# Output projection of the self-attention split into two half-contraction steps and respread, with layer norm and x1 transposes, over the scheduled work order

A Trainium2 kernel in raw Bass, reviewed for correctness before it was run.

## The reference

~~~python
import numpy as np
import jax
import jax.numpy as jnp
def _softmax(x, axis=-1):
    return jax.nn.softmax(x, axis=axis)
def _gelu(x):
    return jax.nn.gelu(x, approximate=True)
def _silu(x):
    return jax.nn.silu(x)
def _sigmoid(x):
    return jax.nn.sigmoid(x)
def _layernorm(x, axis=-1, eps=1e-05):
    m = jnp.mean(x, axis=axis, keepdims=True)
    v = jnp.var(x, axis=axis, keepdims=True)
    return (x - m) / jnp.sqrt(v + eps)
def _scatter_add(tgt, idx, src, axis=0):
    return tgt.at[idx].add(src)
def _segment_sum(src, seg, n):
    return jax.ops.segment_sum(src, seg, n)
kernel_name = 'mk_decoder_postln_d1_seqx_r8_eb2bc0'
def setup_inputs(seed: int=0):
    np.random.seed(seed)
    _w = jnp.asarray
    def _rec_inputs():
        import jax
        import jax.numpy as jnp
        _rk = jax.random.key(seed)
        x = -0.0005207 + 1.001 * jax.random.normal(jax.random.fold_in(_rk, 1), (2, 256, 512), jnp.float32)
        _lenS = 256 - jax.random.randint(jax.random.fold_in(_rk, 7), (2,), 0, max(1, 256 // 4) + 1, jnp.int32)
        _lenS2 = 512 - jax.random.randint(jax.random.fold_in(_rk, 8), (2,), 0, max(1, 512 // 4) + 1, jnp.int32)
        _ctx_4096P = jax.random.normal(jax.random.fold_in(_rk, 11), (2, 16, 512), jnp.float32)
        _ctx_4096c = jax.random.dirichlet(jax.random.fold_in(_rk, 511), 0.3 * jnp.ones((16,), jnp.float32), (2, 512))
        _ctx_4096t = jnp.einsum('bsk,bkd->bsd', _ctx_4096c, _ctx_4096P)
        _ctx_4096t = _ctx_4096t * jax.lax.rsqrt(jnp.mean(jnp.square(_ctx_4096t)) + 1e-12) * 0.953939
        ctx_4096 = -0.00010331 + 0.999899 * (_ctx_4096t + 0.3 * jax.random.normal(jax.random.fold_in(_rk, 611), (2, 512, 512), jnp.float32))
        return (x, ctx_4096)
    x, ctx_4096 = _rec_inputs()
    def _L0_attn_setup():
        import jax, jax.numpy as jnp
        import numpy as np
        import math
        HIDDEN = 512
        NUM_HEADS = 32
        HEAD_DIM = HIDDEN // NUM_HEADS
        SCALE = 1.0 / HEAD_DIM
        def _alibi_slopes(n_heads: int) -> np.ndarray:
            cp2 = 2 ** math.floor(math.log2(n_heads))
            base = 2 ** (-2 ** (-(math.log2(cp2) - 3)))
            slopes = base ** np.arange(1, cp2 + 1, dtype=np.float32)
            if cp2 != n_heads:
                extra_base = 2 ** (-2 ** (-(math.log2(2 * cp2) - 3)))
                n_rem = min(cp2, n_heads - cp2)
                extra = extra_base ** np.arange(1, 1 + 2 * n_rem, 2, dtype=np.float32)
                slopes = np.concatenate([slopes, extra])
            return slopes.astype(np.float32)
        key = jax.random.key(seed)
        k1, k2, k3, k4, k5 = jax.random.split(key, 5)
        B, S = (2, 256)
        return {'hidden_states': jax.random.normal(k1, (B, S, HIDDEN), dtype=jnp.float32), 'w_attn': jax.random.normal(k2, (HIDDEN, 3 * HIDDEN), dtype=jnp.float32) * 0.02, 'b_attn': jnp.zeros((3 * HIDDEN,), dtype=jnp.float32), 'w_proj': jax.random.normal(k3, (HIDDEN, HIDDEN), dtype=jnp.float32) * 0.02, 'b_proj': jnp.zeros((HIDDEN,), dtype=jnp.float32)}
    _L0_attn_all = _L0_attn_setup()
    _L0_attn_in = {k: v for k, v in _L0_attn_all.items() if k in ('w_attn', 'b_attn', 'w_proj', 'b_proj')}
    del _L0_attn_all
    def _L0_xattn_setup():
        import jax, jax.numpy as jnp
        import numpy as np
        HEADS = 32
        KV_HEADS = 8
        HEAD_DIM = 128
        EPS = 1e-06
        def rms_norm(x, w):
            var = jnp.mean(jnp.square(x.astype(jnp.float32)), axis=-1, keepdims=True)
            return (x.astype(jnp.float32) * jax.lax.rsqrt(var + EPS)).astype(x.dtype) * w
        key = jax.random.key(seed)
        ks = jax.random.split(key, 6)
        bsz, n_lat, seq, hidden = (8, 64, 512, 512)
        return {'latents': jax.random.normal(ks[0], (bsz, n_lat, hidden), jnp.float32), 'context': jax.random.normal(ks[1], (bsz, seq, hidden), jnp.float32), 'Wq': jax.random.normal(ks[2], (hidden, HEADS * HEAD_DIM), jnp.float32) * 0.02, 'Wk': jax.random.normal(ks[3], (hidden, KV_HEADS * HEAD_DIM), jnp.float32) * 0.02, 'Wv': jax.random.normal(ks[4], (hidden, KV_HEADS * HEAD_DIM), jnp.float32) * 0.02, 'Wo': jax.random.normal(ks[5], (HEADS * HEAD_DIM, hidden), jnp.float32) * 0.02, 'q_norm_w': jnp.ones((HEAD_DIM,), jnp.float32), 'k_norm_w': jnp.ones((HEAD_DIM,), jnp.float32)}
    _L0_xattn_all = _L0_xattn_setup()
    _L0_xattn_in = {k: v for k, v in _L0_xattn_all.items() if k in ('Wq', 'Wk', 'Wv', 'Wo', 'q_norm_w', 'k_norm_w')}
    del _L0_xattn_all
    def _L0_ffn_setup():
        import jax, jax.numpy as jnp
        import numpy as np
        B, L, H, Dh, M = (4, 256, 16, 32, 128)
        D = H * Dh
        key = jax.random.key(seed)
        kx, ku, kd, kp = jax.random.split(key, 4)
        x = jax.random.normal(kx, (B, L, D), dtype=jnp.float32)
        up = jax.random.normal(ku, (H, Dh, M), dtype=jnp.float32)
        down = jax.random.normal(kd, (H, M, Dh), dtype=jnp.float32)
        perm = jax.random.permutation(kp, D)
        return {'x': x, 'up': up, 'down': down, 'perm': perm}
    _L0_ffn_all = _L0_ffn_setup()
    _L0_ffn_in = {k: v for k, v in _L0_ffn_all.items() if k in ('up', 'down', 'perm')}
    del _L0_ffn_all
    return {'x': x, 'ctx_4096': ctx_4096, 'L0_attn_w_attn': _L0_attn_in['w_attn'], 'L0_attn_b_attn': _L0_attn_in['b_attn'], 'L0_attn_w_proj': _L0_attn_in['w_proj'], 'L0_attn_b_proj': _L0_attn_in['b_proj'], 'L0_xattn_Wq': _L0_xattn_in['Wq'], 'L0_xattn_Wk': _L0_xattn_in['Wk'], 'L0_xattn_Wv': _L0_xattn_in['Wv'], 'L0_xattn_Wo': _L0_xattn_in['Wo'], 'L0_xattn_q_norm_w': _L0_xattn_in['q_norm_w'], 'L0_xattn_k_norm_w': _L0_xattn_in['k_norm_w'], 'L0_ffn_up': _L0_ffn_in['up'], 'L0_ffn_down': _L0_ffn_in['down'], 'L0_ffn_perm': _L0_ffn_in['perm']}
def reference(x, ctx_4096, L0_attn_w_attn, L0_attn_b_attn, L0_attn_w_proj, L0_attn_b_proj, L0_xattn_Wq, L0_xattn_Wk, L0_xattn_Wv, L0_xattn_Wo, L0_xattn_q_norm_w, L0_xattn_k_norm_w, L0_ffn_up, L0_ffn_down, L0_ffn_perm):
    import jax
    import jax.numpy as jnp
    def _L0_attn_ref(hidden_states, w_attn, b_attn, w_proj, b_proj):
        import jax, jax.numpy as jnp
        import numpy as np
        import math
        HIDDEN = 512
        NUM_HEADS = 32
        HEAD_DIM = HIDDEN // NUM_HEADS
        SCALE = 1.0 / HEAD_DIM
        def _alibi_slopes(n_heads: int) -> np.ndarray:
            cp2 = 2 ** math.floor(math.log2(n_heads))
            base = 2 ** (-2 ** (-(math.log2(cp2) - 3)))
            slopes = base ** np.arange(1, cp2 + 1, dtype=np.float32)
            if cp2 != n_heads:
                extra_base = 2 ** (-2 ** (-(math.log2(2 * cp2) - 3)))
                n_rem = min(cp2, n_heads - cp2)
                extra = extra_base ** np.arange(1, 1 + 2 * n_rem, 2, dtype=np.float32)
                slopes = np.concatenate([slopes, extra])
            return slopes.astype(np.float32)
        B, S, _ = hidden_states.shape
        H, D = (NUM_HEADS, HEAD_DIM)
        qkv = hidden_states @ w_attn + b_attn
        q, k, v = jnp.split(qkv, 3, axis=-1)
        q = q.reshape(B, S, H, D)
        k = k.reshape(B, S, H, D)
        v = v.reshape(B, S, H, D)
        scores = jnp.einsum('bqhd,bkhd->bhqk', q, k) * SCALE
        slopes = jnp.asarray(_alibi_slopes(H))
        pos = jnp.arange(S)
        rel = pos[None, :] - pos[:, None]
        bias = slopes[:, None, None] * rel[None, :, :]
        causal = rel <= 0
        scores = jnp.where(causal[None, None], scores + bias[None], -jnp.inf)
        attn = jax.nn.softmax(scores, axis=-1)
        out = jnp.einsum('bhqk,bkhd->bqhd', attn, v).reshape(B, S, HIDDEN)
        return out @ w_proj + b_proj
    def _L0_xattn_ref(latents, context, Wq, Wk, Wv, Wo, q_norm_w, k_norm_w):
        import jax, jax.numpy as jnp
        import numpy as np
        HEADS = 32
        KV_HEADS = 8
        HEAD_DIM = 128
        EPS = 1e-06
        def rms_norm(x, w):
            var = jnp.mean(jnp.square(x.astype(jnp.float32)), axis=-1, keepdims=True)
            return (x.astype(jnp.float32) * jax.lax.rsqrt(var + EPS)).astype(x.dtype) * w
        bsz, q_len, hidden = latents.shape
        kv = jnp.concatenate([context, latents], axis=1)
        kv_len = kv.shape[1]
        groups = HEADS // KV_HEADS
        q = (latents @ Wq).reshape(bsz, q_len, HEADS, HEAD_DIM).transpose(0, 2, 1, 3)
        k = (kv @ Wk).reshape(bsz, kv_len, KV_HEADS, HEAD_DIM).transpose(0, 2, 1, 3)
        v = (kv @ Wv).reshape(bsz, kv_len, KV_HEADS, HEAD_DIM).transpose(0, 2, 1, 3)
        q = rms_norm(q, q_norm_w)
        k = rms_norm(k, k_norm_w)
        qg = q.reshape(bsz, KV_HEADS, groups, q_len, HEAD_DIM)
        scale = 1.0 / np.sqrt(HEAD_DIM)
        scores = jnp.einsum('bhgqd,bhkd->bhgqk', qg, k) * scale
        probs = jax.nn.softmax(scores.astype(jnp.float32), axis=-1).astype(q.dtype)
        out = jnp.einsum('bhgqk,bhkd->bhgqd', probs, v)
        out = out.reshape(bsz, HEADS, q_len, HEAD_DIM).transpose(0, 2, 1, 3)
        out = out.reshape(bsz, q_len, HEADS * HEAD_DIM)
        return out @ Wo
    def _L0_ffn_ref(x, up, down, perm):
        import jax, jax.numpy as jnp
        import numpy as np
        B, L, H, Dh, M = (4, 256, 16, 32, 128)
        D = H * Dh
        b, l, Dm = x.shape
        h, d = (up.shape[0], up.shape[1])
        unperm = jnp.argsort(perm)
        t = x.reshape(b * l, Dm)
        t = t[:, perm]
        t = t.reshape(b * l, h, d)
        t = jnp.einsum('bhd,hdm->bhm', t, up)
        t = jax.nn.gelu(t, approximate=False)
        t = jnp.einsum('bhm,hmd->bhd', t, down)
        t = t.reshape(b * l, h * d)
        t = t[:, unperm]
        out = t.reshape(b, l, Dm)
        return out
    x = _layernorm(x + _L0_attn_ref(x, L0_attn_w_attn, L0_attn_b_attn, L0_attn_w_proj, L0_attn_b_proj), axis=-1)
    x = _layernorm(x + _L0_xattn_ref(x, ctx_4096, L0_xattn_Wq, L0_xattn_Wk, L0_xattn_Wv, L0_xattn_Wo, L0_xattn_q_norm_w, L0_xattn_k_norm_w), axis=-1)
    x = _layernorm(x + _L0_ffn_ref(x, L0_ffn_up, L0_ffn_down, L0_ffn_perm), axis=-1)
    return x
_drawn_inputs = setup_inputs
def setup_inputs(seed=0):
    import zlib
    import numpy as np
    out = dict(_drawn_inputs(seed))
    spreads = {'L0_attn_b_attn': (0.0, 0.1),
     'L0_attn_b_proj': (0.0, 0.1),
     'L0_xattn_q_norm_w': (1.0, 0.6),
     'L0_xattn_k_norm_w': (1.0, 0.6)}
    factors = {}
    for name, (base, spread) in spreads.items():
        noise = np.random.default_rng([zlib.crc32(name.encode()), seed]).standard_normal(out[name].shape)
        drawn = base * np.exp(spread * noise) if base else spread * noise
        out[name] = jnp.asarray(drawn.astype(out[name].dtype))
    for name, factor in factors.items():
        out[name] = (out[name] * factor).astype(out[name].dtype)
    return out
~~~

## The kernel before

This version passed the check below.

Parts that the change does not touch are left out, as marked.

~~~python
from contextlib import ExitStack
import concourse.bass as bass
from concourse import mybir
P = 128
ALU = mybir.AluOpType
ACT = mybir.ActivationFunctionType
AX = mybir.AxisListType
F32 = mybir.dt.float32
F32R = mybir.dt.float32r
I32 = mybir.dt.int32
B, S, D = 2, 256, 512
TOK = B * S
TT = TOK // P
KT = D // P
C = 512
CT = C // P
LN_EPS = 1e-5
SA_HEADS, SA_DIM = 32, 16
SA_SCALE = 1.0 / SA_DIM
SLOPES = [2.0 ** (-(h + 1) / 4) for h in range(SA_HEADS)]
MASKED = -1e36
XH, KVH, HD = 32, 8, 128
GRP = XH // KVH
KEYS = C + S
KTL = KEYS // P
HALF = KEYS // 2
X_SCALE = float(HD) ** -0.5
RMS_EPS = 1e-6
FH, FD, FM = 16, 32, 128
HPT = P // FD
def three_passes(nc, out, a_hi, a_lo, b_hi, b_lo, first, last):
    nc.tensor.matmul(out, a_hi, b_hi, start=first, stop=False)
    nc.tensor.matmul(out, a_hi, b_lo, start=False, stop=False)
# ... lines 34 to 36 left out
class Tensors:
    def __init__(self, nc, ctx):
        self.nc, self.ctx = nc, ctx
    def sb(self, name, shape, dt=F32):
        return self.ctx.enter_context(self.nc.sbuf_tensor(name, shape, dt))
    def sem(self, name):
        return self.ctx.enter_context(self.nc.semaphore(name))
HB = SA_HEADS * B
PER_TILE = P // SA_DIM
LT = S // P
ROWS = B * (CT + LT)
PARTS = 8
QUAD = 4
QUADS = [(b, m, odd) for b in range(B) for m in range(KT) for odd in range(2)]
NQ = len(QUADS)
def order_of_work():
    order = [("S", 0), ("W", 5), ("V", 0), ("E", (0, 0)), ("V", 1), ("E", (0, 1)), ("V", 2), ("E", (0, 2)), ("CT", 0), ("CX", 0), ("V", 3),
             ("E", (0, 3)), ("R", (0, 0)), ("W", 6), ("R", (0, 1))]
    q = 0
    def parts(count):
        nonlocal q
        for _ in range(count):
            n, r = divmod(q, PARTS)
            if r in (1, 3) and n >= 1:
                order.append(("KT", (n - 1, r // 2)))
            if r == 5 and n + 1 < B * CT:
                order.append(("CT", n + 1))
            order.append(("part", (n, r)))
            if r in (1, 3) and n >= 1:
                order.append(("KX", (n - 1, r // 2)))
            if r == 5 and n + 1 < B * CT:
                order.append(("CX", n + 1))
            q += 1
    for c in range(NQ):
        more, pair, mid = c + 1 < NQ, c % 2 == 0 and c >= 2, c - NQ // 2
        if more:
            order.append(("S", c + 1))
        if pair:
            order.append(("PV", c // 2 - 1))
        for i in range(QUAD):
            if mid == 0 and i == 1:
                parts(q % 2)
                order += [("Y", 0), ("Y", 1)]
            elif mid == 0 and i >= 2:
                order.append(("LN", i - 2))
                parts(1)
            elif mid == 1 and i < 2:
                order.append(("X1", i))
                parts(1)
            elif mid == 1:
                parts(1)
                order.append(("XT", i - 2))
            else:
                parts(1)
            if more:
                order.append(("E", (c + 1, i)))
            if pair and i == 0:
                order.append(("A", c // 2 - 1))
            if i == 3 and more:
                order.append(("R", (c + 1, 0)))
            order.append(("T", (c, i)))
        if c < NQ - 4:
            parts(1)
        if c == 3:
            order.append(("W", 7))
        if more:
            order.append(("R", (c + 1, 1)))
        if c == NQ - 2:
            order.append(("W", 8))
    parts(q % 2)
    order += [("PV", NQ // 2 - 1), ("A", NQ // 2 - 1), ("Q", 0), ("Y", 2), ("Y", 3), ("LN", 2)]
    parts(2)
    order += [("X1", 2), ("LN", 3), ("Q", 1), ("X1", 3)]
    parts(max(0, (B * CT + 2) * PARTS - q))
    order += [("XT", 2), ("XT", 3)]
    parts(ROWS * PARTS - 2 - q)
    order.append(("Q", 2))
    parts(4)
    order.append(("Q", 3))
    parts(3)
    assert q == ROWS * PARTS + 5
    return order
def self_attention_and_keys(nc, d, k):
    with ExitStack() as ctx:
        t = Tensors(nc, ctx)
        xT_hi, xT_lo = k.x1_hi, k.x1_lo
        w_raw = k.wq_raw
        w_hi = t.sb("w_hi", [P, 4, KT, D], F32R)
        w_lo = t.sb("w_lo", [P, 4, KT, D], F32R)
        SLOT = (0, 1, 2, 3, 0, 1, 2)
        ON_VECTOR, ON_POOL = (0, 1, 2, 4, 6, 8), (3, 5, 7)
        kT_odd = t.sb("kT_odd", [P, KT, TOK])
        padded = [v[:].rearrange("p t (g e) -> p t g e", e=2 * SA_DIM) for v in (k.q_sq, k.q)]
        NCOLS = 3 * KT + 2
        col_rows = t.sb("col_rows", [NCOLS, P])
        cols = t.sb("cols", [P, NCOLS])
        nw = t.sb("nw", [P, 1])
        even = t.sb("even", [P, 1])
        odd = t.sb("odd", [P, 1])
        even_bias = t.sb("even_bias", [P, KT])
        minus_half = k.minus_half
        c_raw, rel = k.k_raw0[:, 0:D], k.k_raw0[:, D:D + S]
        bias = t.sb("alibi", [P, QUAD, S])
        s_sb = t.sb("s_self", [P, 2, QUAD, 3 * P])
# ... lines 141 to 168 left out
        xt_ps, xt_hi, xt_lo = t.sem("xt_ps"), t.sem("xt_hi"), t.sem("xt_lo")
        w_his, w_los, late_los = t.sem("w_his"), t.sem("w_los"), t.sem("late_los")
        col_ps, col_out, nw_made = t.sem("col_ps"), t.sem("col_out"), t.sem("nw_made")
        qk_ps, q_out, k_out = t.sem("qk_ps"), t.sem("q_out"), t.sem("k_out")
        k_odd_out = t.sem("k_odd_out")
        v_ps, v_out = t.sem("v_ps"), t.sem("v_out")
        bias_made = t.sem("alibi_made")
        s_ps, s_half, s_out = t.sem("s_ps_self"), t.sem("s_half_self"), t.sem("s_out_self")
        p_made, rinv_made, norm_made = t.sem("p_made_self"), t.sem("rinv_made_self"), t.sem("norm_made_self")
        pt_ps, pt_out, o_ps = t.sem("pt_ps_self"), t.sem("pt_out_self"), t.sem("o_ps_self")
        at_hi, at_lo = t.sem("at_hi_self"), t.sem("at_lo_self")
        xb_made = t.sem("xb_made")
        y_ps, y_sum, y_stats, y_mv = t.sem("y_ps1"), t.sem("y_sum1"), t.sem("y_stats1"), t.sem("y_mv1")
        var_made, rstd_made, x1_made = t.sem("var_made1"), t.sem("rstd_made1"), t.sem("x1_made")
        x1t_ps, x1t_hi, x1t_lo = t.sem("x1t_ps"), t.sem("x1t_hi"), t.sem("x1t_lo")
        c_in = t.sem("c_in")
        ct_ps, ct_hi, ct_lo = t.sem("ct_ps"), t.sem("ct_hi"), t.sem("ct_lo")
        g_ps = t.sem("group_ps")
        kg_out, ksq_made, kss_made, kms_made = t.sem("kg_out"), t.sem("ksq_made"), t.sem("kss_made"), t.sem("kms_made")
        kinv_made, knrm_made = t.sem("kinv_made"), t.sem("knrm_made")
        vg_out = t.sem("vg_out")
        kt_ps, kt_out = t.sem("kt_ps"), t.sem("kt_out")
        q_ps, q_rows_out, ss_part = t.sem("q_ps_cross"), t.sem("q_rows_out"), t.sem("ss_part1")
        k_store, v_store = t.sem("k_store"), t.sem("v_store")
        block = ctx.enter_context(nc.Block())
        ORDER = order_of_work()
        GH = KVH // 2
        RING, GROUPS = (4, 7), (5, 6)
        before = {4: ("V", 0), 7: ("V", 3), 5: ("V", 1), 6: ("V", 2)}
        place = {}
        for what, a in ORDER:
            if what in ("T", "PV", "CT", "KT", "XT"):
                at = RING[sum(1 for e in place if e[0] in ("T", "PV", "CT", "KT", "XT")) % 2]
            elif what == "Y" or what == "part" and a[1] % 2 == 0 and a[0] < ROWS:
                at = GROUPS[sum(1 for e in place if e[0] in ("Y", "part")) % 2]
            else:
                continue
            place[what, a] = at, before[at]
            before[at] = what, a
        def bank_of(what, a):
            if what == "part":
                a = (a[0], a[1] - a[1] % 2)
            return place[what, a][0]
        def tokens(j):
            return slice(j * P, (j + 1) * P)
        def rows_of(n):
            b, j = (n % B, n // B) if n < B * CT else ((n - B * CT) // LT, CT + (n - B * CT) % LT)
            return b * KTL + j
        def split_of(p, i):
            if p < 7:
                return w_hi[:, SLOT[p], i, :], w_lo[:, SLOT[p], i, :]
            if p == 7:
                return k.wq_hi[:, i, :], k.wq_lo[:, i, :]
            return first_wq_hi[:, i, :], first_wq_lo[:, i, :]
        @block.sync
        def _(sp):
            def load_weights(p):
                name, g = (("w_attn", 0), ("w_attn", 1), ("w_attn", 2), ("Wk", 0), ("Wk", 1), ("Wv", 0), ("Wv", 1),
                           ("w_proj", 0), ("Wq", 0))[p]
                for i in range(KT):
                    if p > 0 and p - 1 in ON_VECTOR:
                        sp.wait_ge(w_los, KT * ON_VECTOR.index(p - 1) + i + 1)
                    elif p > 0:
                        sp.wait_ge(late_los, KT * ON_POOL.index(p - 1) + i + 1)
                    sp.dma_start(w_raw[:, i, :], d[name][i * P:(i + 1) * P, g * D:(g + 1) * D]).then_inc(w_in[i], 16)
            def load_context(n):
                if n >= 1:
                    sp.wait_ge(ct_ps, n)
                sp.dma_start(c_raw, d["ctx"][n % 2, n // 2 * P:(n // 2 + 1) * P, :]).then_inc(c_in, 16)
            for i in range(TT):
                sp.dma_start(x[:, i, :], d["x"].rearrange("b s d -> (b s) d")[tokens(i), :]).then_inc(x_in[i], 16)
            load_weights(0)
            sp.dma_start(col_rows[0:3 * KT, :], d["b_attn"].rearrange("(m p) -> m p", p=P)).then_inc(bias_in, 16)
            sp.dma_start(col_rows[3 * KT:3 * KT + 1, :], d["q_norm"].rearrange("(a n) -> a n", a=1)).then_inc(bias_in, 16)
            sp.dma_start(col_rows[3 * KT + 1:NCOLS, :], d["k_norm"].rearrange("(a n) -> a n", a=1)).then_inc(bias_in, 16)
            load_weights(1)
# ... lines 245 to 251 left out
            k_view = k.kT_dram.rearrange("h p (n e) -> p h n e", e=P)
            for n in range(ROWS):
                if n + 2 < B * CT:
                    load_context(n + 2)
# ... lines 256 to 262 left out
                sp.dma_start(k_view[:, :, rows_of(n), :], kT_st[:]).then_inc(k_store, 16)
            sp.wait_ge(v_store, 16 * ROWS)
            sp.wait_ge(k_store, 16 * ROWS)
            sp.dma_start(k.k_raw0[:], k.kT_dram[0, :, 0:KEYS]).then_inc(k.k_in[0], 16)
        @block.gpsimd
        def _(pool):
# ... lines 269 to 279 left out
            def late_lo(p):
                for i in range(KT):
                    pool.wait_ge(w_his, KT * p + i + 1)
                    hi, lo = split_of(p, i)
                    nc.gpsimd.tensor_tensor(lo, w_raw[:, i, :], f32(hi), ALU.subtract).then_inc(late_los, 1)
            def alibi(c, i):
                b, m, odds = QUADS[c]
# ... lines 287 to 290 left out
                nc.gpsimd.tensor_scalar(bias[:, i, :], rel, -SLOPES[h], 1.0, ALU.mult, ALU.mult).then_inc(bias_made, 1)
            def normalise(c, half):
                pool.wait_ge(rinv_made, 2 * c + half + 1)
                for i in (2 * half, 2 * half + 1):
                    nc.gpsimd.tensor_scalar(s_sb[:, c % 2, i, 0:P], s_sb[:, c % 2, i, 0:P], rinv[:, c % 2, i, 0:1], 1.0,
                                            ALU.mult, ALU.mult).then_inc(norm_made, 1)
# ... lines 297 to 306 left out
            for what, a in ORDER:
                if what == "W" and a == 7:
                    late_lo(a)
                elif what == "R":
                    c, half = a
                    normalise(c, half)
                    if c + 1 < NQ:
                        alibi(c + 1, 2 * half)
                        alibi(c + 1, 2 * half + 1)
                elif what == "part":
                    n, r = a
                    if r in (3, 5) and n < ROWS:
                        g = r // 2 - 1
                        w = slice(GH * g, GH * (g + 1))
                        pool.wait_ge(kms_made, 2 * n + g + 1)
                        nc.gpsimd.tensor_tensor(k_inv[:, w], k_ms[:, w], minus_half[:, w], ALU.pow).then_inc(kinv_made, 1)
                elif what == "LN":
                    pool.wait_ge(var_made, a + 1)
                    nc.gpsimd.tensor_tensor(rstd[:, a:a + 1], var[:, a:a + 1], minus_half[:, 0:1], ALU.pow)\
                        .then_inc(rstd_made, 1)
        @block.scalar
        def _(act):
# ... lines 329 to 331 left out
            def context_hi(n):
                act.wait_ge(ct_ps, n + 1)
                nc.scalar.activation(cT_hi[:, n % 2, :, :], bank[:, bank_of("CT", n), :].rearrange("p (k t) -> p k t", k=KT),
                                     ACT.Copy).then_inc(ct_hi, 1)
            def exponentials(c, i):
# ... lines 337 to 342 left out
            def attention_hi(n):
                b, m, _ = QUADS[2 * n]
                act.wait_ge(o_ps, n + 1)
                nc.scalar.activation(xT_hi[:, m, b * S:(b + 1) * S], bank[:, bank_of("PV", n), 0:S], ACT.Identity,
                                     bias=cols[:, 2 * KT + m:2 * KT + m + 1]).then_inc(at_hi, 1)
            def keys_transposed(n, g):
# ... lines 349 to 351 left out
                nc.scalar.activation(kT_st[:, GH * g:GH * (g + 1), :].rearrange("p h e -> p (h e)"),
                                     bank[:, bank_of("KT", (n, g)), :], ACT.Copy, scale=nw[:]).then_inc(kt_out, 1)
            def part(n, r):
                if r in (2, 4) and n < ROWS:
                    g = r // 2 - 1
                    w = slice(GH * g, GH * (g + 1))
# ... lines 358 to 360 left out
                    nc.scalar.activation(k_rows[:, w, :].rearrange("p h e -> p (h e)"),
                                         bank[:, bank_of("part", (n, 2 * g)), :], ACT.Copy).then_inc(kg_out, 1)
                    act.wait_ge(kg_out, 2 * n + g + 1)
                    if 2 * n + g >= 1:
# ... lines 365 to 391 left out
            for what, a in ORDER:
# ... lines 393 to 405 left out
                elif what == "W":
# ... lines 407 to 410 left out
                    if a == 8:
                        act.wait_ge(s_ps, QUAD * NQ)
                    for i in range(KT):
                        weights_hi(a, i)
# ... lines 415 to 418 left out
                elif what == "XT":
                    act.wait_ge(x1t_ps, a + 1)
                    nc.scalar.activation(xT_hi[:, :, tokens(a)],
                                         bank[:, bank_of("XT", a), :].rearrange("p (k t) -> p k t", k=KT), ACT.Copy)\
                        .then_inc(x1t_hi, 1)
                elif what == "Q":
# ... lines 425 to 427 left out
        def _(dve):
# ... lines 429 to 439 left out
            def context_lo(n):
                dve.wait_ge(ct_hi, n + 1)
                nc.vector.tensor_tensor(cT_lo[:, n % 2, :, :], bank[:, bank_of("CT", n), :].rearrange("p (k t) -> p k t", k=KT),
                                        f32(cT_hi[:, n % 2, :, :]), ALU.subtract).then_inc(ct_lo, 1)
            def softmax_shift(c, i):
                dve.wait_ge(s_ps, QUAD * c + i + 1)
                dve.wait_ge(bias_made, QUAD * c + i + 1)
                for qt, (a, e, rel0) in enumerate(((0, P, P), (P, 3 * P, 0))):
                    nc.vector.tensor_tensor_reduce(out=s_sb[:, c % 2, i, a:e], in0=bank[:, i, a:e],
# ... lines 449 to 451 left out
                        .then_inc(s_out if qt else s_half, 1)
            def reciprocals(c, half):
                dve.wait_ge(p_made, 2 * QUAD * c + QUAD * (half + 1))
                w = slice(2 * half, 2 * half + 2)
                nc.vector.reciprocal(rinv[:, c % 2, w, :], rsum[:, c % 2, w, :]).then_inc(rinv_made, 1)
            def take_transposed(c, i):
                if c == 0 and i == 0:
                    dve.wait_ge(xb_made, TT)
                dve.wait_ge(pt_ps, QUAD * c + i + 1)
                nc.vector.tensor_copy(pT[:, c % 2, i, :], bank[:, bank_of("T", (c, i)), 0:3 * P]).then_inc(pt_out, 1)
            def attention_lo(n):
                b, m, _ = QUADS[2 * n]
                w = slice(b * S, (b + 1) * S)
                dve.wait_ge(at_hi, n + 1)
                nc.vector.scalar_tensor_tensor(out=xT_lo[:, m, w], in0=bank[:, bank_of("PV", n), 0:S],
                                               scalar=cols[:, 2 * KT + m:2 * KT + m + 1], in1=f32(xT_hi[:, m, w]),
                                               op0=ALU.add, op1=ALU.subtract).then_inc(at_lo, 1)
            def take_values(n, g):
                dve.wait_ge(g_ps, 4 * n + g + 3)
                if n >= 1:
                    dve.wait_ge(v_store, 16 * n)
                nc.vector.tensor_copy(v_st[:, GH * g:GH * (g + 1), :].rearrange("p h e -> p (h e)"),
                                      bank[:, bank_of("part", (n, 4 + 2 * g)), :]).then_inc(vg_out, 1)
            def part(n, r):
                if r == 0 and n >= 1:
                    take_values(n - 1, 1)
                if n == ROWS:
                    return
                if r in (3, 5):
# ... lines 481 to 494 left out
            for j in range(TT):
                dve.wait_ge(xt_hi, j + 1)
                nc.vector.tensor_tensor(xT_lo[:, :, tokens(j)], bank[:, j, :].rearrange("p (k t) -> p k t", k=KT),
                                        f32(xT_hi[:, :, tokens(j)]), ALU.subtract).then_inc(xt_lo, 1)
            for p in range(2):
                for i in range(KT):
# ... lines 501 to 514 left out
            for what, a in ORDER:
# ... lines 516 to 526 left out
                elif what == "A":
                    attention_lo(a)
                elif what == "part":
                    part(*a)
                elif what == "LN":
                    dve.wait_ge(y_ps, a + 1)
                    dve.wait_ge(xb_made, a + 1)
                    nc.vector.tensor_tensor(x[:, a, :], bank[:, bank_of("Y", a), :], x[:, a, :], ALU.add).then_inc(y_sum, 1)
                    dve.wait_ge(y_sum, a + 1)
                    nc.vector.bn_stats(stats[:, a, :], x[:, a, :]).then_inc(y_stats, 1)
                    dve.wait_ge(y_stats, a + 1)
                    nc.vector.bn_aggr(mv[:, a, :], stats[:, a, :]).then_inc(y_mv, 1)
                    dve.wait_ge(y_mv, a + 1)
                    nc.vector.tensor_scalar(var[:, a:a + 1], mv[:, a, 1:2], LN_EPS, None, ALU.add).then_inc(var_made, 1)
                elif what == "XT":
                    dve.wait_ge(x1t_hi, a + 1)
                    nc.vector.tensor_tensor(xT_lo[:, :, tokens(a)],
                                            bank[:, bank_of("XT", a), :].rearrange("p (k t) -> p k t", k=KT),
                                            f32(xT_hi[:, :, tokens(a)]), ALU.subtract).then_inc(x1t_lo, 1)
                elif what == "X1":
                    dve.wait_ge(rstd_made, a + 1)
                    nc.vector.tensor_scalar(x[:, a, :], x[:, a, :], mv[:, a, 0:1], rstd[:, a:a + 1],
                                            ALU.subtract, ALU.mult).then_inc(x1_made, 1)
                elif what == "Q" and a < TT - 1:
                    dve.wait_ge(q_rows_out, a + 1)
                    for g in range(GRP):
                        w = slice(g * HD, (g + 1) * HD)
                        nc.vector.tensor_tensor_reduce(out=k.q_sq[:, a, w], in0=bank[:, a, w], in1=k.q[:, a, w],
                                                       scale=1.0, scalar=0.0, op0=ALU.mult, op1=ALU.add,
                                                       accum_out=k.q_ss[:, a * GRP + g:a * GRP + g + 1])\
                            .then_inc(ss_part, 1)
        @block.tensor
        def _(pe):
            def drained(what, a):
                held, i = place[what, a][1]
                if held == "V":
                    pe.wait_ge(v_out, 2 * (i + 1))
                elif held == "T":
                    pe.wait_ge(pt_out, QUAD * i[0] + i[1] + 1)
                elif held == "PV":
                    pe.wait_ge(at_lo, i + 1)
                elif held == "CT":
                    pe.wait_ge(ct_lo, i + 1)
                elif held == "KT":
                    pe.wait_ge(kt_out, 2 * i[0] + i[1] + 1)
                elif held == "XT":
                    pe.wait_ge(x1t_lo, i + 1)
                elif held == "Y":
                    pe.wait_ge(y_sum, i + 1)
                elif i[1] < 4:
                    pe.wait_ge(kg_out, 2 * i[0] + i[1] // 2 + 1)
                else:
                    pe.wait_ge(vg_out, 2 * i[0] + i[1] // 2 - 1)
            pe.wait_ge(const, 4)
            for j in range(TT):
                pe.wait_ge(x_in[j], 16)
                for i in range(KT):
                    last = nc.tensor.transpose(bank[:, j, tokens(i)], x[:, j, i * P:(i + 1) * P], ident[:])
                last.then_inc(xt_ps, 1)
            pe.wait_ge(xt_lo, TT)
            for m in range(2 * KT):
                if m == 1:
                    pe.wait_ge(bias_in, 48)
                    nc.tensor.transpose(bank[:, 7, 0:NCOLS], col_rows[:], ident[0:NCOLS, 0:NCOLS]).then_inc(col_ps, 1)
                if m == 3:
                    pe.wait_ge(col_out, 1)
                if m >= KT:
                    pe.wait_ge(q_out, m - KT + 1)
                w = tokens(m % KT)
                for i in range(KT):
                    if m % KT == 0:
                        pe.wait_ge(w_los, m + i + 1)
                    last = three_passes(nc, bank[:, 4 + m % KT, :], w_hi[:, m // KT, i, w], w_lo[:, m // KT, i, w],
                                        xT_hi[:, i, :], xT_lo[:, i, :], i == 0, i == KT - 1)
                last.then_inc(qk_ps, 1)
            def values(j):
                if j == 0:
                    pe.wait_ge(w_los, 3 * KT)
                pe.wait_ge(k_odd_out, j + 1)
                for i in range(KT):
                    last = three_passes(nc, bank[:, 4 + j, :], xT_hi[:, i, tokens(j)], xT_lo[:, i, tokens(j)],
                                        w_hi[:, 2, i, :], w_lo[:, 2, i, :], i == 0, i == KT - 1)
                last.then_inc(v_ps, 1)
            def scores(c):
                b, m, odds = QUADS[c]
                keys = kT_odd if odds else kT_even
                if c >= 1:
                    pe.wait_ge(s_out, QUAD * c)
                if c < NQ // 2:
                    pe.wait_ge(k_out, m + 1)
                    pe.wait_ge(k_odd_out, m + 1)
                for qt in range(LT):
                    for i in range(QUAD):
                        r = slice(32 * i, 32 * (i + 1))
                        last = nc.tensor.matmul(bank[:, i, qt * P:(2 * qt + 1) * P],
                                                qT[r, m, b * S + qt * P:b * S + (qt + 1) * P],
                                                keys[r, m, b * S:b * S + (qt + 1) * P], start=True, stop=True)
                        if qt == LT - 1:
                            last.then_inc(s_ps, 1)
            def transposes(c, i):
                pe.wait_ge(norm_made, 2 * (QUAD * c + i + 1))
                drained("T", (c, i))
                for j in range(3):
                    last = nc.tensor.transpose(bank[:, bank_of("T", (c, i)), tokens(j)], s_sb[:, c % 2, i, tokens(j)], ident[:])
                last.then_inc(pt_ps, 1)
            def weigh_values(n):
                b, m, _ = QUADS[2 * n]
                at = bank_of("PV", n)
                pe.wait_ge(pt_out, 2 * QUAD * (n + 1))
                drained("PV", n)
                for odds in range(2):
                    for kt in range(LT):
                        for i in range(QUAD):
                            last = nc.tensor.matmul(bank[32 * i:32 * (i + 1), at, kt * P:S],
                                                    padded[odds][:, 2 * b + kt, QUAD * m + i, :],
                                                    pT[:, odds, i, 2 * kt * P:(2 + kt) * P],
                                                    start=odds == 0 and kt == 0, stop=odds == 1 and kt == LT - 1)
                last.then_inc(o_ps, 1)
            def context_transposes(n):
                pe.wait_ge(c_in, 16 * (n + 1))
                drained("CT", n)
                for i in range(KT):
                    last = nc.tensor.transpose(bank[:, bank_of("CT", n), tokens(i)], c_raw[:, tokens(i)], ident[:])
                last.then_inc(ct_ps, 1)
            def key_transposes(n, g):
                pe.wait_ge(knrm_made, 2 * n + g + 1)
                drained("KT", (n, g))
                for h in range(GH):
                    last = nc.tensor.transpose(bank[:, bank_of("KT", (n, g)), tokens(h)], k_rows[:, GH * g + h, :], ident[:])
                last.then_inc(kt_ps, 1)
            def part(n, r):
                if n == ROWS:
                    return
                if r % 2 == 0:
                    drained("part", (n, r))
                    if n == 0 and 3 + r // 2 in ON_POOL:
                        pe.wait_ge(late_los, KT * (ON_POOL.index(3 + r // 2) + 1))
                    elif n == 0:
                        pe.wait_ge(w_los, KT * (ON_VECTOR.index(3 + r // 2) + 1))
                if n < B * CT:
                    if r == 0:
                        pe.wait_ge(ct_lo, n + 1)
                    rows_hi, rows_lo = cT_hi[:, n % 2, :, :], cT_lo[:, n % 2, :, :]
                else:
                    if r == 0:
                        pe.wait_ge(x1t_lo, n - B * CT + 1)
                    w = tokens(n - B * CT)
                    rows_hi, rows_lo = xT_hi[:, :, w], xT_lo[:, :, w]
                slot = SLOT[3 + r // 2]
                for i in range(2 * (r % 2), 2 * (r % 2) + 2):
                    last = three_passes(nc, bank[:, bank_of("part", (n, r)), :], rows_hi[:, i, :], rows_lo[:, i, :],
                                        w_hi[:, slot, i, :], w_lo[:, slot, i, :], i == 0, i == KT - 1)
                if r % 2:
                    last.then_inc(g_ps, 1)
            for what, a in ORDER:
                if what == "V":
                    values(a)
                elif what == "S":
                    scores(a)
                elif what == "T":
                    transposes(*a)
                elif what == "PV":
                    weigh_values(a)
                elif what == "CT":
                    context_transposes(a)
                elif what == "KT":
                    key_transposes(*a)
                elif what == "part":
                    part(*a)
                elif what == "Y":
                    pe.wait_ge(late_los, 3 * KT)
                    pe.wait_ge(at_lo, KT * (a // LT + 1))
                    drained("Y", a)
                    for i in range(KT):
                        last = three_passes(nc, bank[:, bank_of("Y", a), :], xT_hi[:, i, tokens(a)], xT_lo[:, i, tokens(a)],
                                            k.wq_hi[:, i, :], k.wq_lo[:, i, :], i == 0, i == KT - 1)
                    last.then_inc(y_ps, 1)
                elif what == "XT":
                    pe.wait_ge(x1_made, a + 1)
                    drained("XT", a)
                    for i in range(KT):
                        last = nc.tensor.transpose(bank[:, bank_of("XT", a), tokens(i)], x[:, a, i * P:(i + 1) * P], ident[:])
                    last.then_inc(x1t_ps, 1)
                elif what == "Q":
                    pe.wait_ge(x1t_lo, a + 1)
                    if a == 0:
                        pe.wait_ge(s_out, QUAD * NQ)
                        pe.wait_ge(w_los, 6 * KT)
                    for i in range(KT):
                        last = three_passes(nc, bank[:, a, :], xT_hi[:, i, tokens(a)], xT_lo[:, i, tokens(a)],
                                            first_wq_hi[:, i, :], first_wq_lo[:, i, :], i == 0, i == KT - 1)
                    last.then_inc(q_ps, 1)
UNITS = 2 * B
UT = 4
TILES = UNITS * UT
PIECE = 4
RING = 3
FILLERS = ((("W", 2), ("QT", 2), ("QT", 3), ("W", 3)),
           (("Q", 0), None, None, ("Q", 1)),
           (("Q", 2), ("QT", 0), ("QT", 1), ("W", 0)),
           (("Q", 3), None, None, ("W", 1)))
LAST_FILLERS = ((("W", 2), ("QT", 2), ("QT", 3), None),
                (("W", 3), None, None, None),
                (None, None, None, ("W", 0)),
                (None, None, None, ("W", 1)))
class Turn:
    BEFORE = 2
    EACH = UNITS * KTL + 2 * TT + TT
    def __init__(self, i, first=False, more=True, ahead=True):
        self.i, self.first, self.more, self.ahead = i, first, more, ahead
# ... lines 737 to 748 left out
    def fillers(self, s):
        kept = []
        for f in (FILLERS if self.more else LAST_FILLERS)[s]:
            from_before = s == 0 and f is not None and f[0] == "W"
            of_next = f is not None and (f[0] == "Q" or s == 2 and f[0] == "QT")
            kept.append(None if from_before and self.first or of_next and not self.more else f)
        return kept
    def scored(self, s):
        return self.more or s < UNITS - 1
    def tensor_order(self, s):
        f = self.fillers(s)
        order = [("T", 0), ("S", 0), ("T", 1), f[0], f[1], ("T", 2), ("O", 0), ("S", 1), ("T", 3), ("O", 1),
                 ("S", 2), ("T", 4), ("O", 2), ("S", 3), ("T", 5), ("O", 3), f[2], f[3], ("O", 4), ("O", 5)]
        if not self.scored(s):
            order.append(order.pop(-3))
        return [e for e in order if e is not None and (e[0] != "S" or self.scored(s))]
    def scalar_order(self, s):
        f = self.fillers(s)
        order = [("T", 0), ("T", 1), ("E", 0), f[0], f[1], ("T", 2), ("T", 3), ("E", 1), ("T", 4), ("E", 2),
                 ("T", 5), ("E", 3), f[2], f[3], ("O", 0)]
        return [e for e in order if e is not None and (e[0] != "E" or self.scored(s))]
    def vector_order(self, s):
        f = self.fillers(s)
        order = [("T", 0), ("M", 0), ("T", 1), ("I", 0), f[0], f[1], ("T", 2), ("M", 1), ("T", 3), ("M", 2), ("I", 1),
                 ("T", 4), ("M", 3), ("I", 2), ("T", 5), ("I", 3), f[2], f[3], ("O", 0)]
        if not self.scored(s):
            order.append(order.pop(-2))
        return [e for e in order if e is not None and (e[0] not in "MI" or self.scored(s))]
assert Turn.EACH % RING == 0
def cross_attention(nc, d, k):
# ... lines 779 to 1253 left out
def feed_forward(nc, d, k):
    with ExitStack() as ctx:
# ... lines 1256 to 1277 left out
        block = ctx.enter_context(nc.Block())
        def tokens(j):
            return slice(j * P, (j + 1) * P)
        @block.sync
# ... lines 1282 to 1301 left out
        def _(act):
# ... lines 1303 to 1309 left out
            def result_hi(i):
                act.wait_ge(y_ps, i + 1)
                nc.scalar.activation(yT_hi[:, i, :], bank[:, 4 + i, :], ACT.Copy).then_inc(y_hi, 1)
            def gelus(i):
                for r in range(HPT):
                    if r == 0 and i >= 2:
                        act.wait_ge(y_ps, i - 1)
                    act.wait_ge(h_ps, HPT * i + r + 1)
                    nc.scalar.activation(hid[:, i % 2, r, :], bank[:, r, :], ACT.Gelu).then_inc(h_out, 1)
# ... lines 1319 to 1326 left out
        def _(dve):
# ... lines 1328 to 1341 left out
            for j in range(TT):
                dve.wait_ge(xt_hi, j + 1)
                nc.vector.tensor_tensor(xT_lo[:, :, tokens(j)], bank[:, j, :].rearrange("p (k t) -> p k t", k=KT),
                                        f32(xT_hi[:, :, tokens(j)]), ALU.subtract).then_inc(xt_lo, 1)
            def permuted_lo(i):
                dve.wait_ge(t_hi, i + 1)
# ... lines 1348 to 1355 left out
            for i in range(TT):
                dve.wait_ge(z_ps, i + 1)
                nc.vector.tensor_tensor(x[:, i, :], bank[:, i, :], x[:, i, :], ALU.add).then_inc(y_sum, 1)
                dve.wait_ge(y_sum, i + 1)
                statistics(i)
                if i > 0:
# ... lines 1362 to 1364 left out
        def _(pe):
# ... lines 1366 to 1392 left out
            def down_products(i):
# ... lines 1394 to 1396 left out
                for r in range(HPT):
                    last = nc.tensor.matmul(bank[FD * r:FD * (r + 1), 4 + i, :], down[:, i, r, :], hid[:, i % 2, r, :],
                                            start=True, stop=True)
                last.then_inc(y_ps, 1)
            for b in range(B):
                pe.wait_ge(xt_lo, S // P * (b + 1))
# ... lines 1403 to 1420 left out
def build(nc, d):
    with ExitStack() as ctx:
# ... lines 1423 to 1446 left out
        k.bank = ctx.enter_context(nc.psum_tensor("bank", [P, 8, 512], F32))
        k.kT_dram = nc.dram_tensor("kT_by_head", [KVH, HD, B * KEYS], F32, kind="Internal").ap()
        k.v_dram = nc.dram_tensor("v_by_head", [KVH, P, B * KEYS], F32, kind="Internal").ap()
# ... lines 1450 to 1452 left out
_INS = {"x": "x", "ctx": "ctx_4096", "w_attn": "L0_attn_w_attn", "b_attn": "L0_attn_b_attn",
# ... lines 1454 to 1456 left out
def kernel(**inputs):
# ... lines 1458 to 1462 left out
    for name, given in _INS.items():
        a = np.ascontiguousarray(inputs[given])
        arrays[f"in_{name}"] = a
        d[name] = nc.dram_tensor(f"in_{name}", a.shape, mybir.dt.from_np(a.dtype), kind="ExternalInput").ap()
    d["out"] = nc.dram_tensor("out", (B, S, D), F32, kind="ExternalOutput").ap()
# ... lines 1468 to 1470 left out
~~~

## The change

The output projection of the first two token tiles used to run as two whole blocks inside one quad of the self-attention, followed closely by layer norm. The change splits each projection `Y` into two halves of the contraction, keyed `(j, half)`, so that it interleaves with softmax transposes the way the key and value `part` steps already do. `LN`, `X1` and `XT` for these tiles move out over the next three quads. Bank placement, `bank_of` and `drained` are adapted so that both halves share one PSUM bank and only the second half signals `y_ps`.

~~~diff
--- before.py
+++ after.py
@@ -73,20 +73,24 @@
             order.append(("S", c + 1))
         if pair:
             order.append(("PV", c // 2 - 1))
         for i in range(QUAD):
-            if mid == 0 and i == 1:
+            if mid == 0 and i == 2:
                 parts(q % 2)
-                order += [("Y", 0), ("Y", 1)]
-            elif mid == 0 and i >= 2:
-                order.append(("LN", i - 2))
+                order.append(("Y", (0, 0)))
+            elif mid == 0 and i == 3:
+                order.append(("Y", (0, 1)))
+            elif mid == 1 and i == 0:
+                order.append(("Y", (1, 1)))
+            elif mid == 1 and i in (1, 3):
                 parts(1)
-            elif mid == 1 and i < 2:
-                order.append(("X1", i))
+                order.append(("LN", i // 2))
+            elif mid == 2 and i in (1, 3):
+                order.append(("X1", i // 2))
                 parts(1)
-            elif mid == 1:
+            elif mid == 3 and i in (1, 3):
                 parts(1)
-                order.append(("XT", i - 2))
+                order.append(("XT", i // 2))
             else:
                 parts(1)
             if more:
                 order.append(("E", (c + 1, i)))
@@ -94,18 +98,20 @@
                 order.append(("A", c // 2 - 1))
             if i == 3 and more:
                 order.append(("R", (c + 1, 0)))
             order.append(("T", (c, i)))
-        if c < NQ - 4:
+        if mid == 0:
+            order.append(("Y", (1, 0)))
+        elif c < NQ - 4:
             parts(1)
         if c == 3:
             order.append(("W", 7))
         if more:
             order.append(("R", (c + 1, 1)))
         if c == NQ - 2:
             order.append(("W", 8))
     parts(q % 2)
-    order += [("PV", NQ // 2 - 1), ("A", NQ // 2 - 1), ("Q", 0), ("Y", 2), ("Y", 3), ("LN", 2)]
+    order += [("PV", NQ // 2 - 1), ("A", NQ // 2 - 1), ("Q", 0), ("Y", (2, 0)), ("Y", (2, 1)), ("Y", (3, 0)), ("Y", (3, 1)), ("LN", 2)]
     parts(2)
     order += [("X1", 2), ("LN", 3), ("Q", 1), ("X1", 3)]
     parts(max(0, (B * CT + 2) * PARTS - q))
     order += [("XT", 2), ("XT", 3)]
@@ -198,17 +204,19 @@
         place = {}
         for what, a in ORDER:
             if what in ("T", "PV", "CT", "KT", "XT"):
                 at = RING[sum(1 for e in place if e[0] in ("T", "PV", "CT", "KT", "XT")) % 2]
-            elif what == "Y" or what == "part" and a[1] % 2 == 0 and a[0] < ROWS:
+            elif what == "Y" and a[1] == 0 or what == "part" and a[1] % 2 == 0 and a[0] < ROWS:
                 at = GROUPS[sum(1 for e in place if e[0] in ("Y", "part")) % 2]
             else:
                 continue
             place[what, a] = at, before[at]
             before[at] = what, a
         def bank_of(what, a):
             if what == "part":
                 a = (a[0], a[1] - a[1] % 2)
+            elif what == "Y":
+                a = (a, 0)
             return place[what, a][0]
         def tokens(j):
             return slice(j * P, (j + 1) * P)
         def rows_of(n):
@@ -571,9 +579,9 @@
                     pe.wait_ge(kt_out, 2 * i[0] + i[1] + 1)
                 elif held == "XT":
                     pe.wait_ge(x1t_lo, i + 1)
                 elif held == "Y":
-                    pe.wait_ge(y_sum, i + 1)
+                    pe.wait_ge(y_sum, i[0] + 1)
                 elif i[1] < 4:
                     pe.wait_ge(kg_out, 2 * i[0] + i[1] // 2 + 1)
                 else:
                     pe.wait_ge(vg_out, 2 * i[0] + i[1] // 2 - 1)
@@ -693,15 +701,18 @@
                     key_transposes(*a)
                 elif what == "part":
                     part(*a)
                 elif what == "Y":
-                    pe.wait_ge(late_los, 3 * KT)
-                    pe.wait_ge(at_lo, KT * (a // LT + 1))
-                    drained("Y", a)
-                    for i in range(KT):
-                        last = three_passes(nc, bank[:, bank_of("Y", a), :], xT_hi[:, i, tokens(a)], xT_lo[:, i, tokens(a)],
+                    j, half = a
+                    if half == 0:
+                        pe.wait_ge(late_los, 3 * KT)
+                        pe.wait_ge(at_lo, KT * (j // LT + 1))
+                        drained("Y", a)
+                    for i in (2 * half, 2 * half + 1):
+                        last = three_passes(nc, bank[:, bank_of("Y", j), :], xT_hi[:, i, tokens(j)], xT_lo[:, i, tokens(j)],
                                             k.wq_hi[:, i, :], k.wq_lo[:, i, :], i == 0, i == KT - 1)
-                    last.then_inc(y_ps, 1)
+                    if half:
+                        last.then_inc(y_ps, 1)
                 elif what == "XT":
                     pe.wait_ge(x1_made, a + 1)
                     drained("XT", a)
                     for i in range(KT):
~~~

## The check

The check is the build for the chip, then a run in the instruction-level simulator with its race detector on. The run must end, and the outputs must be finite and agree with the reference within bounds. The ways it can end:

A. it passes
B. a data race: two accesses to the same memory (SBUF, PSUM or DRAM) that nothing orders, a PSUM bank conflict among them
C. a semaphore race: a wait that different increments can meet, or an increment or clear that is not ordered with a wait and can change what the wait sees
D. deadlock or hang: instructions wait on each other for ever, whether the build finds the cycle, the simulator stops, or the run times out
E. NaN or inf turns up in an output or on the way
F. wrong values: finite, but they differ from the reference by more than the check allows
G. a read of memory that was never written or still holds another tile's data, or an access out of bounds
H. the build refuses the kernel: no space, an operand or instruction that the hardware rules do not allow, or a check of the builder such as low-precision accumulation
I. the chip stops the program with an error

## The review, before the run

**Accumulation over the halves.** `start=i == 0` is true only in half 0 and `stop` comes at `i == KT - 1` in half 1. The steps between the halves write banks 0-3 (scores) and 4 or 7 (transposes), never the bank of the open group, so its written-bits survive. `y_ps` still rises once per tile, matching `dve.wait_ge(y_ps, a + 1)`. Safe.

**Keys and counts.** Only `(j, 0)` is placed; `bank_of("Y", a)` maps an integer to `(a, 0)`; `drained` uses `y_sum` with `i[0] + 1`. q is 40 after quads 0-7, 42 after quad 8, 46 after 9, 56 after 11, 72 after 15, then 74, 80, 94, 98, 101. The assertion `q == ROWS * PARTS + 5` holds.

**Buffers.** `xT_hi`/`xT_lo` columns of tile a are overwritten by `XT` only after y_ps, y_sum, rstd and x1_made, so the projection has read them. `part (8, 0)` now falls in quad 14, after both `XT` steps of quad 11. `Y (0, 0)` follows `A 3` in quad 8, so `at_lo >= 4` can be met. Numerics are the same sums in the same order.

**Bank waits around the moved `Y`: least trusted.** Group banks alternate 5, 6. Rows 0-4 take 20 placements, so `part (5, 0)` is number 20 and takes bank 5. `Y (0, 0)` is number 21 in bank 6. `Y (1, 0)` is number 22 in bank 5, so its previous holder is `part (5, 0)`.

- `Y (0, 0)` waits for `part (4, 6)`: vg_out >= 10. The vector engine reaches this at `part (5, 0)`, in quad 8, i = 0. Safe.
- `Y (1, 0)` waits for `part (5, 0)`: `pe.wait_ge(kg_out, 2 * i[0] + i[1] // 2 + 1)`, that is kg_out >= 11.

The 11th kg_out comes from the scalar engine, under `if r in (2, 4) and n < ROWS`, when it handles `part (5, 2)`. That step must be reachable on the scalar engine without anything the tensor engine issues after `Y (1, 0)`.

New order from quad 8: `part (5,0)`, `part (5,1)`, then `parts(q % 2)` adds nothing because q = 42, `Y (0,0)`, `Y (0,1)`, `E (9,3)`, `R (9,0)`, `T (8,3)`, `Y (1,0)`, `R (9,1)`. Quad 9 follows: `S 10`, `Y (1,1)`, `E (10,0)`, `T (9,0)`, `part (5,2)`, `LN 0`.

The waits close a circle:
- The tensor engine stands at `Y (1, 0)` for kg_out >= 11; kg_out is 10. It has not issued `S 10`.
- The scalar engine must pass `E (10, 0)` before `part (5, 2)`. Its exponentials take `s_sb` from the vector engine's shift of quad 10.
- The vector engine stands in `softmax_shift(10, 0)` at `dve.wait_ge(s_ps, QUAD * c + i + 1)`, that is s_ps >= 41. The first 40 increments come from quads 0-9; the 41st needs `S 10`.

In the old order `part (5, 2)` came in quad 8, with only `E (9, 1)` between it and `Y 1`. The scores for that were already issued by `S 9` at the head of quad 8, so the scalar engine could get there and free bank 5. The new order puts an `S` between the waiting `Y` and the step that drains its bank.

The body of `exponentials` and the scalar dispatch are among the omitted lines. An escape would need `E` not to depend on its scores, or `part` to be handled out of order. Neither fits the visible code, where the same `for what, a in ORDER` drives the tensor, scalar and vector engines.

**Later waits.** `part (5, 2)` waits for y_sum >= 1 and `part (5, 4)` for y_sum >= 2. `LN 0` and `LN 1` each follow those parts, but the vector work before them needs only earlier tensor steps. The tail order `Y (2,0)` to `Y (3,1)` starts on a closed pair. These add no further cycle.

Chances: A 4, B 1, C 1, D 91, E 0, F 1, G 1, H 1, I 0.

Forecast: D

## The result

The version deadlocked.

~~~text
DeadlockException: Deadlock detected!
simulate(): machine quiescent with 47 timeline(s) still parked — deadlock:
  core 0 I-1010: parked on SemWait { wait: SyncWait { sync_type: semaphore, id: 132, ant_name: Some("s_half_self"), wait_mode: sem_ge_imm, wait_value: Some(41), wait_reg: None }, receive_overhead_ns: 4 }
  core 0 I-160: parked on SemWait { wait: SyncWait { sync_type: semaphore, id: 166, ant_name: Some("kt_out"), wait_mode: sem_ge_imm, wait_value: Some(10), wait_reg: None }, receive_overhead_ns: 0 }
  core 0 I-1728: parked on SemWait { wait: SyncWait { sync_type: semaphore, id: 131, ant_name: Some("s_ps_self"), wait_mode: sem_ge_imm, wait_value: Some(41), wait_reg: None }, receive_overhead_ns: 11 }
  core 0 I-3052: parked on DeviceAcquire { device: Engine { engine: PE, component: WAIT_STAGE }, role: OTHER, parts: DeviceParts { mask: 65535, mode: 0 } }
  core 0 I-3052: parked on SemWait { wait: SyncWait { sync_type: semaphore, id: 158, ant_name: Some("kg_out"), wait_mode: sem_ge_imm, wait_value: Some(11), wait_reg: None }, receive_overhead_ns: 29 }
  core 0 I-3053: parked on DeviceAcquire { device: Engine { engine: PE, component: WAIT_STAGE }, role: OTHER, parts: DeviceParts { mask: 65535, mode: 0 } }
  core 0 I-3054: parked on DeviceAcquire { device: Engine { engine: PE, component: WAIT_STAGE }, role: OTHER, parts: DeviceParts { mask: 65535, mode: 0 } }
  core 0 I-3055: parked on DeviceAcquire { device: Engine { engine: PE, component: WAIT_STAGE }, role: OTHER, parts: DeviceParts { mask: 65535, mode: 0 } }
  core 0 I-3056: parked on DeviceAcquire { device: Engine { engine: PE, component: WAIT_STAGE }, role: OTHER, parts: DeviceParts { mask: 65535, mode: 0 } }
  core 0 I-3057: parked on DeviceAcquire { device: Engine { engine: PE, component: WAIT_STAGE }, role: OTHER, parts: DeviceParts { mask: 65535, mode: 0 } }
  core 0 I-3059: parked on DeviceAcquire { device: Engine { engine: PE, component: WAIT_STAGE }, role: OTHER, parts: DeviceParts { mask: 65535, mode: 0 } }
  core 0 I-3060: parked on DeviceAcquire { device: Engine { engine: PE, component: WAIT_STAGE }, role: OTHER, parts: DeviceParts { mask: 65535, mode: 0 } }
  core 0 I-3064: parked on DeviceAcquire { device: Engine { engine: PE, component: ISSUE_QUEUE }, role: OTHER, parts: DeviceParts { mask: 65535, mode: 0 } }
  core 0 I-483: parked on SemWait { wait: SyncWait { 
~~~

## The repair

A later version passed the same check. Against the failing version:

~~~diff
--- before.py
+++ after.py
@@ -74,40 +74,41 @@
         if pair:
             order.append(("PV", c // 2 - 1))
         for i in range(QUAD):
             if mid == 0 and i == 2:
                 parts(q % 2)
                 order.append(("Y", (0, 0)))
             elif mid == 0 and i == 3:
                 order.append(("Y", (0, 1)))
             elif mid == 1 and i == 0:
-                order.append(("Y", (1, 1)))
-            elif mid == 1 and i in (1, 3):
+                order.append(("LN", 0))
                 parts(1)
-                order.append(("LN", i // 2))
-            elif mid == 2 and i in (1, 3):
+            elif mid == 1 and i < 3:
+                order.append(("Y", (1, i - 1)))
+            elif mid == 1:
+                parts(1)
+                order.append(("LN", 1))
+            elif mid == 2 and i in (0, 2):
                 order.append(("X1", i // 2))
                 parts(1)
-            elif mid == 3 and i in (1, 3):
+            elif mid in (2, 3) and i == 5 - 2 * (mid - 1):
                 parts(1)
-                order.append(("XT", i // 2))
+                order.append(("XT", mid - 2))
             else:
                 parts(1)
             if more:
                 order.append(("E", (c + 1, i)))
             if pair and i == 0:
                 order.append(("A", c // 2 - 1))
             if i == 3 and more:
                 order.append(("R", (c + 1, 0)))
             order.append(("T", (c, i)))
-        if mid == 0:
-            order.append(("Y", (1, 0)))
-        elif c < NQ - 4:
+        if c < NQ - 4:
             parts(1)
         if c == 3:
             order.append(("W", 7))
         if more:
             order.append(("R", (c + 1, 1)))
         if c == NQ - 2:
             order.append(("W", 8))
     parts(q % 2)
     order += [("PV", NQ // 2 - 1), ("A", NQ // 2 - 1), ("Q", 0), ("Y", (2, 0)), ("Y", (2, 1)), ("Y", (3, 0)), ("Y", (3, 1)), ("LN", 2)]
~~~

## Which parts matter

Each of these was run through the same check:

- only the part of the repair at lines 83 to 92 (from `order.append(("Y", (1, 1)))`) of the failing version: deadlocked, as before

## Why

The fault is the place given to `Y (1, 0)` by `if mid == 0: order.append(("Y", (1, 0)))`, at the end of quad 8. It goes ahead of `S 10`, while the step that empties its bank is ordered behind `E (10, 0)`.

**What `Y (1, 0)` waits for.** Group banks alternate 5, 6 by count. Rows 0 to 4 take placements 0 to 19. `part (5, 0)` is number 20 (bank 5), `Y (0, 0)` is 21 (bank 6) and `Y (1, 0)` is 22 (bank 5). Its previous holder is `part (5, 0)`, so `drained` emits `pe.wait_ge(kg_out, 2 * i[0] + i[1] // 2 + 1)`, which is 11. That is the `kg_out` 11 in the message, with other PE instructions parked behind it.

**Who raises it.** Each row gives two `kg_out` increments, at `part (n, 2)` and `part (n, 4)` on the scalar engine. Number 11 comes at `part (5, 2)`. Quad 8 issues only `part (5, 0)` and `part (5, 1)`, because q goes from 40 to 42.

**The order.** `T (8, 3)`, `Y (1, 0)`, `R (9, 1)`, `S 10`, `Y (1, 1)`, `E (10, 0)`, `T (9, 0)`, `part (5, 2)`, `LN 0`.

- The tensor engine stands at `Y (1, 0)`; `S 10` is behind it.
- The vector engine, at `softmax_shift(10, 0)`, needs `s_ps` at QUAD * 10 + 1 = 41. Quads 0 to 9 give 40. The message shows `s_ps_self` 41.
- `s_half` 41 would come from that same shift. The scalar wait itself lies in omitted lines; the parked `s_half_self` 41 fits `E (10, 0)`.
- `part (5, 2)` lies after `E (10, 0)` on the scalar engine, so `kg_out` stays at 10.

The parked `kt_out` 10 is downstream: it needs `KT (4, 1)`, ordered just before `part (5, 3)`.

The passing version also made `Y 1` wait for `kg_out` 11. There `part (5, 2)` came in quad 8, and the scores it had to pass were already issued by `S 9`.

**The repair.** Two pieces act together. Quad 8 now ends with `parts(1)`, issuing `part (5, 2)` before `S 10`. `Y (1, 0)` moves to quad 9, i = 1.

`part (5, 2)` is now number 22 in bank 5. It still waits for `kg_out` 11, but the scalar engine reaches that step without `S 10`. `Y (1, 0)` becomes number 23 in bank 6, behind `Y (0, 0)`. It needs `y_sum` 1, which `LN 0` supplies at quad 9, i = 0. Every wait in this stretch is met by work that can be reached. This removes the cycle; it does not hide it.

**The partial run.** Lines 83 to 92 alone deadlocked, so they are not enough. They leave the old `Y (1, 0)` in place and add a second one. The second overwrites the `place` entry: the holder becomes `("Y", (1, 0))`, and the early copy would wait for `y_sum` 2, its own tile's result. That reading comes from the code, as the run's message is not printed; the run may not show the same cycle.

The `parts(1)` piece alone (not run) would leave `bank_of("Y", 1)` without a placed key, so neither piece stands by itself.

The new places for `X1` and `XT` take no part in the cycle (not run without them). Putting `LN 0` at the head of quad 9 is probably not essential either (not run), since, as far as the printed lines show, the tensor steps that the vector work before its old place needs all precede `Y (1, 0)`.

## On a chip

It would hang on a chip too: the semaphore waits form a closed circle, and the Trainium skill's page on debugging hangs lists an unsatisfiable set of waits as a cause of kernel hangs. The skill's page "TensorE: Matmul & The Clock Gate" says that only weight loads are pulled ahead while matmuls keep program order, so the matmuls of `S 10` could not slip past the blocked `Y (1, 0)`. No run on a chip is shown.

## The review in hindsight

The forecast was right, and for the right cause. The deciding step was to number the placements, find that `Y (1, 0)` follows `part (5, 0)` in bank 5, turn that into "kg_out >= 11", and look for the producer in the new order. Placing `S 10` and `E (10, 0)` between the waiter and `part (5, 2)` then closed the circle. The message confirms both computed values, `kg_out` 11 and `s_ps_self` 41. The review also named `exponentials` and the scalar dispatch as omitted and said what an escape would require; the parked `s_half_self` 41 fits its reading.

One small inaccuracy: it says that in the old order only `E (9, 1)` lay between `Y 1` and `part (5, 2)`. `T (8, 1)` and `LN 0` lie there too. Of the tensor engine's steps `LN 0` needs only `Y 0`, and the tensor engine issues `T (8, 1)` after `Y 1`. The conclusion was not affected, since `drained` makes `Y 1` wait only for `kg_out`.

## What to carry to other kernels

When a step moves in a work order that several in-order engines share, recompute which buffer it is given and who held that buffer before, because inserting or moving a step that takes a buffer can shift the alternation for steps after it. Then find the step that releases the previous holder, and list what the releasing engine must pass to get there. If any of that needs work the waiting engine issues later, such as the next block's scores, the order deadlocks. A wait value that was harmless in the old order, as `kg_out` 11 was here, has to be checked again in the new one.
